# Quantised cross-attention product with residual, then a masked codebook feed-forward layer

A Trainium2 kernel in raw Bass, and a series of changes to it. Each change is traced through the code, then its result is given.

Sixteen 128-row tiles of `x` are normalised and quantised to 8 bits, turned on the tensor engine, and multiplied with the quantised context `q2` into four PSUM banks. The vector engine adds the residual into `x1`, whose second normalisation `x2` is turned and kept as a high and a low part in `xT`, scored against centroids and spilled to DRAM. A second phase multiplies the spilled tiles by weights built from codebooks and one-hot codes, masks the result and adds it to the spilled `x1`. Several SBUF regions serve more than one purpose: `r_ctx`, `r_xT` and `r_x1` hold setup data first and tiles later. Each engine runs its own program, and counted semaphores order every hand-over.

## The inputs

The reference program's inputs, by name, type and shape:

~~~text
x: float32 [2, 1024, 2048]
ctx_4096: float32 [2, 2048, 2048]
L0_xattn_x1_scale: float32 [1]
L0_xattn_x1_zp: float32 [1]
L0_xattn_x2_scale: float32 [1]
L0_xattn_x2_zp: float32 [1]
L0_ffn_codebooks: float32 [32, 128, 64]
L0_ffn_bias: float32 [2048]
L0_ffn_ln_weight: float32 [32]
L0_ffn_codes: int32 [32, 2048]
L0_ffn_centroids: int32 [32, 32]
~~~

## The kernel

This version passes the check below. Parts that the changes do not touch are left out, as marked.

~~~python
from contextlib import ExitStack
import numpy as np
import concourse.bass as bass
from concourse import mybir
ALU = mybir.AluOpType
ACT = mybir.ActivationFunctionType
AX = mybir.AxisListType
F32 = mybir.dt.float32
F16 = mybir.dt.float16
U8 = mybir.dt.uint8
I32 = mybir.dt.int32
P = 128
NB = 512
EPS = 1e-5
X_SCALE = 256.0
W_TOP = 2.0 ** 14
TINY = 2.0 ** -100
def wait(engine, semaphore, value):
    if not (isinstance(value, int) and value <= 0):
        engine.wait_ge(semaphore, value)
class Tile:
    def __init__(self, t, half=None, odd=None):
        self.t = t
        self.half = t // 2 if half is None else half
        self.odd = t % 2 if odd is None else odd
def xattn_ffn(nc, x, ctx, s1, z1, s2, z2, codebooks, bias, lnw, codes, centroids, out):
    B, S, D = x.shape
    K, N = ctx.shape[1], ctx.shape[2]
    C, J, SUB = codebooks.shape
    O = codes.shape[1]
    NCL = centroids.shape[1]
    T = B * S // P
    TB = T // B
    KP = K // (2 * P)
    KT = D // P
    OB = O // NB
    G = KT // 4
# ... lines 38 to 41 left out
    x1_dram = nc.dram_tensor("x1_spill", [T, P, D], F32).ap()
    xT_dram = nc.dram_tensor("x2T_spill", [T + 1, P, D], F32).ap()
    codes_dram = nc.dram_tensor("codes_u8", [OB, C, NB], U8).ap()
    cent_dram = nc.dram_tensor("centroids_u8", [C, NCL], U8).ap()
    with ExitStack() as es:
        def sb(name, shape, dt):
            return es.enter_context(nc.sbuf_tensor(name, shape, dt))
        def sem(name):
            return es.enter_context(nc.semaphore(name))
# ... lines 51 to 73 left out
        c8 = r_big[:, KP * 2 * N:].bitcast(U8).rearrange("p (k e n) -> p k e n", k=KP, e=2)
        codes0 = r_big[:, 6 * 2 * N:8 * 2 * N].bitcast(U8)[:, 0:C * NB]
        xt = [r_x[:, 0:D], r_x[:, D:2 * D]]
        x1 = r_x1[:, :]
        x2 = r_x2[:, :]
        xT = r_xT[:, :].rearrange("p (v k t) -> p v k t", v=2, k=KT)
        stage = [r_ctx[:, h * N:(h + 1) * N].rearrange("p (e n) -> p e n", e=2) for h in range(2)]
        q1T = [r_q1T[:, h * K:(h + 1) * K] for h in range(2)]
        cb32 = r_x1[:, :].rearrange("p (c s) -> p c s", c=C)
        codes32 = r_xT[0:C, :].bitcast(I32)
        cent32 = r_ctx[0:C, 0:NCL].bitcast(I32)
        codes8 = r_q1T[0:C, K:K + O // 2].bitcast(U8)
        cent8 = stats2[0:C, :, :].rearrange("p a b -> p (a b)").bitcast(U8)[:, 0:NCL]
# ... lines 87 to 100 left out
        def col(i, n=1):
            return sv[:, i:i + n]
# ... lines 103 to 114 left out
        ps = es.enter_context(nc.psum_tensor("ps", [P, 8, NB], F32))
# ... lines 116 to 142 left out
        cw_ready = sem("cw_ready")
        hot0_ready = sem("hot0_ready")
        w0_built = sem("w0_built")
        w0_dve = sem("w0_drained_dve")
        w0_act = sem("w0_drained_act")
        x_loaded = [sem("x_loaded_even"), sem("x_loaded_odd")]
        ctx_loaded = [sem("ctx_loaded_left"), sem("ctx_loaded_right")]
        c8_ready = sem("c8_ready")
        q2_act = sem("q2_by_act")
        q2_dve = sem("q2_by_dve")
        q2_used = sem("q2_used")
        st1_done = sem("stats1_done")
        mv1_ready = sem("mv1_ready")
# ... lines 156 to 190 left out
        y_early = sem("y_biased_first_tiles")
        y_masked = sem("y_masked")
        out_ready = sem("out_ready")
        out_stored = [sem("out_stored_even"), sem("out_stored_odd")]
        block = es.enter_context(nc.Block())
        CHUNKS = [[0, 1, 2], [3, 4, 5], [6, 7, 8], [9, 10, 11], [12, 13], [14, 15], [], []]
        def q2_by_dve(k, h):
            return h == 0 or k >= 6
        def walk(engine, tile, first, last):
            pairs = (last - first + 1) // 2
            with engine.Fori(0, pairs) as i:
                tile(Tile(i * 2 + first, i + first // 2, first % 2))
                tile(Tile(i * 2 + (first + 1), i + (first + 1) // 2, (first + 1) % 2))
        @block.sync
        def _(sp):
            def load_x(t, h):
                cols = slice(h * D // 2, (h + 1) * D // 2)
                sp.dma_start(xt[t.odd][:, cols], x_v[t.t][:, cols]).then_inc(x_loaded[t.odd], 16)
            def load_ctx(b, k, h):
                wait(sp, c8_ready, (b * KP + k - 1) * 2 + h + 1)
                sp.dma_start(stage[h], ctx_v[b][k, h]).then_inc(ctx_loaded[h], 16)
            load_x(Tile(0), 0)
            load_x(Tile(0), 1)
            for c, src in ((s1_c, s1), (s2_c, s2), (z1_c, z1), (z2_c, z2), (lnw_b[:, :], lnw)):
                sp.dma_start(c, src.partition_broadcast(P)).then_inc(consts_loaded, 16)
            sp.dma_start(codes32, codes).then_inc(codes_loaded, 16)
            sp.dma_start(cent32, centroids).then_inc(cent_loaded, 16)
# ... lines 218 to 225 left out
            sp.wait_ge(cent_stored, 16)
            sp.dma_start(cent8_b, cent_dram.rearrange("c k -> (c k)").partition_broadcast(P)).then_inc(cent_b_loaded, 16)
            sp.wait_ge(codes_stored, 16)
            sp.dma_start(codes0, codes_dram[0].rearrange("c n -> (c n)").partition_broadcast(P)).then_inc(codes0_loaded, 16)
            for k in range(1, KP):
                load_ctx(0, k, 0)
                load_ctx(0, k, 1)
                if k == 3:
                    load_x(Tile(1), 0)
                    load_x(Tile(1), 1)
            def tile(t, more_ctx=False, more_x=True):
                if more_ctx:
                    load_ctx(1, t.t, 0)
                    load_ctx(1, t.t, 1)
                for h in range(2):
                    sp.wait_ge(x1_written, t.t * 4 + (2 * h + 2))
                    if more_x:
                        load_x(Tile(t.t + 2, t.half + 1, t.odd), h)
                    cols = slice(h * D // 2, (h + 1) * D // 2)
                    sp.dma_start(x1_dram[t.t][:, cols], x1[:, cols]).then_inc(x1_stored, 16)
                    if h == 0 and not (isinstance(t.t, int) and t.t == 0):
                        store_xT(t, -1)
            def load_xT(t):
                sp.dma_start(r_ctx[:, t.odd * D:(t.odd + 1) * D], xT_dram[t.t + 1]).then_inc(xT_loaded[t.odd], 16)
            def store_xT(t, d):
                sp.wait_ge(lo_ready, (t.t + d) * 4 + 4)
                sp.dma_start(xT_dram[t.t + (d + 1)], r_xT[:, :].bitcast(F32)).then_inc(xT_stored, 16)
            tile(Tile(0), more_ctx=True)
            walk(sp, lambda t: tile(t, more_ctx=True), 1, 6)
# ... lines 255 to 257 left out
            tile(Tile(13))
            sp.wait_ge(c8_ready, 2 * KP * B)
            sp.wait_ge(xT_stored, 16 * 13)
            load_xT(Tile(0))
# ... lines 262 to 264 left out
            store_xT(Tile(15), 0)
            sp.wait_ge(x1_stored, 32 * T)
            sp.wait_ge(x2_ready, T)
            sp.dma_start(bias_b, bias.partition_broadcast(P)).then_inc(bias_loaded, 16)
            sp.wait_ge(xT_stored, 16 * T)
            sp.wait_ge(score_done, T)
            def load_codes(g):
                odd = g.odd
                wait(sp, hot_ready, (g.t - 1) * 4)
                sp.dma_start(code_g[odd], codes_dram.rearrange("b (g c) n -> (b g) (c n)", c=8)[g.t + 4]
                             .partition_broadcast(P)).then_inc(group_loaded[odd], 16)
            def load_x1(t, stored, blocks):
                wait(sp, out_stored[t.odd], stored)
                sp.dma_start(xo[t.odd][:, 0:len(blocks) * NB],
                             x1_dram[t.t][:, blocks[0] * NB:(blocks[-1] + 1) * NB]).then_inc(xo_loaded[t.odd], 16)
            def step2(t, products, stored, blocks, group=None):
                if group is not None:
                    load_codes(group)
                sp.wait_ge(y_done, products)
                load_xT(t)
                load_x1(t, stored, blocks)
            def store(t, n_out, blocks):
                for n, ob in enumerate(blocks):
                    sp.wait_ge(out_ready, n_out + n + 1)
                    sp.dma_start(out_v[t.t][:, ob * NB:(ob + 1) * NB], xo[t.odd][:, n * NB:(n + 1) * NB]).then_inc(out_stored[t.odd], 16)
            load_codes(Tile(0))
            load_codes(Tile(1))
            load_x1(Tile(0), 0, [0])
            load_x1(Tile(1), 0, [0])
            sp.wait_ge(y_done, 1)
            load_xT(Tile(2))
            sp.wait_ge(y_done, 2)
            load_xT(Tile(3))
            for t in (2, 3):
                store(Tile(t - 2), t - 2, [0])
                load_x1(Tile(t), 16, [0])
            store(Tile(2), 2, [0])
            with sp.Fori(0, 5) as i:
                for j in range(2):
                    t = Tile(i * 2 + (4 + j), i + 2, j)
                    step2(t, t.t - 1, t.half * 16, [0], group=Tile(i * 2 + (2 + j), 0, j))
                    store(Tile(t.t - 1, 0, 1 - t.odd), t.t - 1, [0])
            for t in (14, 15):
                step2(Tile(t), t - 1, (t // 2) * 16, [0])
                store(Tile(t - 1), t - 1, [0])
            blocks = [1, 2, 3]
            step2(Tile(0), T - 1, 16 * 8, blocks)
            store(Tile(15), 15, [0])
            step2(Tile(1), T, 16 * 8, blocks)
            store(Tile(0), T, blocks)
            with sp.Fori(0, 7) as i:
                for j in range(2):
                    t = Tile(i * 2 + (2 + j), i + 1, j)
                    step2(t, t.t * 3 + (T - 3), t.half * 48 + 128, blocks)
                    store(Tile(t.t - 1, 0, 1 - t.odd), t.t * 3 + (T - 3), blocks)
            store(Tile(15), T + 45, blocks)
            for s in out_stored:
                sp.wait_ge(s, 16 * 8 * 4)
        @block.gpsimd
        def _(pool):
            nc.gpsimd.memset(id32[:, :], 0.0).then_inc(ids_cleared, 1)
            nc.gpsimd.memset(eps_c, EPS)
            nc.gpsimd.memset(mhalf, -0.5)
            nc.gpsimd.memset(half_c[:, :], -0.5)
            nc.gpsimd.memset(xs_pm[:, 0:1], X_SCALE)
            nc.gpsimd.memset(xs_pm[:, 1:2], -X_SCALE)
            nc.gpsimd.iota(lane, [[0, 1]], base=0, channel_multiplier=1,
                           allow_small_or_imprecise_dtypes=True).then_inc(pool_consts, 1)
            pool.wait_ge(ids_cleared, 1)
            nc.gpsimd.affine_select(out=id32[:, :], in_=id32[:, :], compare_op=ALU.not_equal, fill=1.0, base=0,
                                    pattern=[[-1, P]], channel_multiplier=1).then_inc(id32_ready, 1)
            pool.wait_ge(pool_consts, 1)
            def ln1(t):
                pool.wait_ge(mv1_ready, t.t + 1)
                nc.gpsimd.tensor_tensor(v1, mv1[:, 1:2], eps_c, ALU.add).then_inc(ln1_var, 1)
                pool.wait_ge(ln1_var, t.t + 1)
                nc.gpsimd.tensor_tensor(r1, v1, mhalf, ALU.pow).then_inc(ln1_rstd, 1)
                pool.wait_ge(ln1_rstd, t.t + 1)
                wait(pool, q1_ready, t.t)
                nc.gpsimd.tensor_tensor(ab1[:, 0:2], r1.to_broadcast([P, 2]), rs_pm, ALU.mult).then_inc(ln1_scale, 1)
                pool.wait_ge(ln1_scale, t.t + 1)
                nc.gpsimd.tensor_tensor(t1, mv1[:, 0:1], ab1[:, 1:2], ALU.mult).then_inc(ln1_prod, 1)
                pool.wait_ge(ln1_prod, t.t + 1)
                nc.gpsimd.tensor_tensor(ab1[:, 2:3], t1, z1_c, ALU.add).then_inc(ln1_ready, 1)
            def ln2(t):
                pool.wait_ge(mv2_ready, t.t + 1)
                nc.gpsimd.tensor_tensor(v2, mv2[:, 1:2], eps_c, ALU.add).then_inc(ln2_var, 1)
                pool.wait_ge(ln2_var, t.t + 1)
                nc.gpsimd.tensor_tensor(r2, v2, mhalf, ALU.pow).then_inc(ln2_rstd, 1)
                pool.wait_ge(ln2_rstd, t.t + 1)
                wait(pool, x2_ready, t.t)
                nc.gpsimd.tensor_tensor(ab2[:, 0:2], r2.to_broadcast([P, 2]), xs_pm, ALU.mult).then_inc(ln2_scale, 1)
                pool.wait_ge(ln2_scale, t.t + 1)
                nc.gpsimd.tensor_tensor(ab2[:, 2:3], mv2[:, 0:1], ab2[:, 1:2], ALU.mult).then_inc(ln2_ready, 1)
            pool.wait_ge(scalars, 4)
            ln1(Tile(0))
            pool.wait_ge(w_abs, 1)
            nc.gpsimd.partition_all_reduce(wmax, wpow[:, 0:1], P, bass.bass_isa.ReduceOp.max).then_inc(w_all, 1)
            def tile(t):
                ln1(Tile(t.t + 1))
                ln2(t)
            ln1(Tile(1))
            ln2(Tile(0))
            walk(pool, tile, 1, 6)
            tile(Tile(7))
            tile(Tile(8))
            walk(pool, tile, 9, 14)
            ln2(Tile(15))
            pool.wait_ge(soft_var, 1)
            nc.gpsimd.tensor_tensor(sm_col[2], sm_col[1], half_c[:, :], ALU.pow).then_inc(soft_rstd, 1)
            pool.wait_ge(masks_part, 1)
            nc.gpsimd.partition_all_reduce(cmask[:, :], lnw_b[:, :], P, bass.bass_isa.ReduceOp.max).then_inc(masks_ready, 1)
        @block.scalar
        def _(act):
            def quantise(t):
                act.wait_ge(x_loaded[t.odd], t.half * 32 + 32)
                act.wait_ge(ln1_ready, t.t + 1)
                wait(act, q1_turned, t.t)
                nc.scalar.activation(q1[:, :], xt[t.odd], ACT.Identity, bias=ab1[:, 2:3],
                                     scale=ab1[:, 0:1]).then_inc(q1_ready, 1)
            def drain_q1T(t):
                act.wait_ge(q1_turned, t.t + 1)
                wait(act, main_done, t.t * 4 - 4)
                nc.scalar.activation(q1T[t.odd], ps[:, 4, :].bitcast(U8), ACT.Identity, bias=nz1).then_inc(q1T_ready, 1)
            def normalise(t):
                act.wait_ge(ln2_ready, t.t + 1)
                nc.scalar.activation(x2, x1, ACT.Identity, bias=ab2[:, 2:3], scale=ab2[:, 0:1]).then_inc(x2_ready, 1)
            def drain_hi(t, g):
                act.wait_ge(x2_turned, t.t * 4 + (g + 1))
                if g == 0:
                    wait(act, xT_stored, t.t * 16)
                nc.scalar.activation(xT[:, 0, 4 * g:4 * g + 4, :], x_ps[g % 2].rearrange("p (k t) -> p k t", k=4),
                                     ACT.Copy).then_inc(hi_ready, 1)
            def widen(b, k, h):
                act.wait_ge(c8_ready, (b * KP + k) * 2 + h + 1)
                if b == 0 and k == 6 and h == 0:
                    act.wait_ge(hot0_ready, KT)
                if b == 1:
                    act.wait_ge(main_done, 4 * TB) if k == KP - 1 else act.wait_ge(q2_used, k + 1)
                cols = slice(h * N // 2, (h + 1) * N // 2)
                nc.scalar.activation(q2[:, k, :, cols], c8[:, k, :, cols], ACT.Identity, bias=nz2).then_inc(q2_act, 1)
            act.wait_ge(id32_ready, 1)
            nc.scalar.activation(id16[:, :], id32[:, :], ACT.Copy).then_inc(id16_ready, 1)
            act.wait_ge(scalars, 4)
            quantise(Tile(0))
            act.wait_ge(cbl_ready, 1)
            drain_q1T(Tile(0))
            act.wait_ge(cw_done, 1)
            nc.scalar.activation(cw[:, :, :], cw_ps, ACT.Copy).then_inc(cw_ready, 1)
            for k in range(KP):
                widen(0, k, 0)
                widen(0, k, 1)
                for w in CHUNKS[k]:
                    if w % 2:
                        act.wait_ge(w0_built, w + 1)
                        nc.scalar.activation(w0[:, w, :, :], w_ps[1], ACT.Copy).then_inc(w0_act, 1)
                if k == 5:
                    quantise(Tile(1))
                if k == 6:
                    act.wait_ge(codes_stored, 16)
                    act.wait_ge(cw_done, 1)
                    drain_q1T(Tile(1))
            def tile(t, last=False):
                before = Tile(t.t - 1, None if isinstance(t.t, int) else 0, 1 - t.odd)
                normalise(before)
                drain_hi(before, 0)
                drain_hi(before, 1)
                if not last:
                    quantise(Tile(t.t + 1, t.half + t.odd, 1 - t.odd))
                drain_hi(before, 2)
                drain_hi(before, 3)
                if not last:
                    drain_q1T(Tile(t.t + 1, t.half + t.odd, 1 - t.odd))
            tile(Tile(1))
            walk(act, tile, 2, 5)
            tile(Tile(6))
            mine = [(k, h) for k in range(KP) for h in range(2) if not q2_by_dve(k, h)]
            normalise(Tile(6))
            widen(1, *mine[0])
            drain_hi(Tile(6), 0)
            drain_hi(Tile(6), 1)
            widen(1, *mine[1])
# ... lines 447 to 458 left out
            for g in range(G):
                drain_hi(Tile(15), g)
            act.wait_ge(soft_shifted, 1)
            nc.scalar.activation(sm[0], sm[1], ACT.Exp).then_inc(soft_exp, 1)
        @block.tensor
        def _(pe):
            def turn_q1(t):
                pe.wait_ge(q1_ready, t.t + 1)
                wait(pe, q1T_ready, t.t)
                pairs = q1[:, :].bitcast(F16)
                for k in range(KP):
                    mm = pe.transpose(q_ps[:, k, :], pairs[:, k * P:(k + 1) * P], id16[:, :])
                mm.then_inc(q1_turned, 1)
            def turn_x2(t, g):
                if g == 0:
                    pe.wait_ge(x2_ready, t.t + 1)
                if g >= 2:
                    pe.wait_ge(lo_ready, t.t * 4 + (g - 1))
                for k in range(4):
                    mm = pe.transpose(x_ps[g % 2][:, k * P:(k + 1) * P],
                                      x2[:, (4 * g + k) * P:(4 * g + k + 1) * P], id32[:, :])
                mm.then_inc(x2_turned, 1)
            def score(t):
                pe.wait_ge(lo_ready, t.t * 4 + 4)
                for k in range(KT):
                    pe.matmul(s_ps[:, 0:2 * NCL], xT[:, 0, k, :], cw[:, k, :], start=(k == 0), stop=False)
                for k in range(KT):
                    mm = pe.matmul(s_ps[:, 0:NCL], xT[:, 1, k, :], cw[:, k, 0:NCL], start=False, stop=(k == KT - 1))
                mm.then_inc(score_done, 1)
            def product(t, k, e, n):
                lhs = q1T[t.odd].rearrange("p (k t e) -> p k t e", k=KP, e=2)
                return pe.matmul(ps[:, n, :], lhs[:, k, :, e], q2[:, k, e, n * NB:(n + 1) * NB],
                                 start=(k == 0 and e == 0), stop=(k == KP - 1 and e == 1))
            def tile(t, last=False):
                before = Tile(t.t - 1, 0, 1 - t.odd)
                pe.wait_ge(q1T_ready, t.t + 1)
                for n in range(4):
                    wait(pe, x1_written, t.t * 4 + (n - 3))
                    for k in range(KP):
                        if (n, k) == (1, 5):
                            turn_x2(before, 0)
                            turn_x2(before, 1)
                        if (n, k) == (2, 4):
                            turn_x2(before, 2)
                            turn_x2(before, 3)
                        if (n, k) == (3, 2) and not last:
                            turn_q1(Tile(t.t + 1, 0, 1 - t.odd))
                        if (n, k) == (3, 6):
                            score(before)
                        for e in range(2):
                            mm = product(t, k, e, n)
                    mm.then_inc(main_done, 1)
            def tile_by_pairs(t, between, ready):
                pe.wait_ge(q1T_ready, t.t + 1)
                for k in range(KP):
                    between(k)
                    for h in range(2):
                        ready(k, h)
                        for e in range(2):
                            for n in (2 * h, 2 * h + 1):
                                if k == 0 and e == 0:
                                    wait(pe, x1_written, t.t * 4 + (n - 3))
                                mm = product(t, k, e, n)
                                if k == KP - 1 and e == 1:
# ... lines 523 to 525 left out
            def build(w, c, banks, one_hot, signal):
                for v, cb in ((0, cbh), (1, cbl)):
                    for e in range(2):
                        mm = pe.matmul(banks[e * SUB:(e + 1) * SUB, v, :], cb[:, 2 * c + e, :],
                                       one_hot[:, e * NB:(e + 1) * NB], start=True, stop=True)
                mm.then_inc(signal, 1)
# ... lines 532 to 559 left out
            def between_7(k):
                if k == 4:
                    turn_x2(Tile(6), 0)
                    turn_x2(Tile(6), 1)
                if k == 6:
                    turn_x2(Tile(6), 2)
                    turn_x2(Tile(6), 3)
                if k == 7:
                    turn_q1(Tile(8))
            tile_by_pairs(Tile(7), between_7, lambda k, h: None)
            score(Tile(6))
            def between_8(k):
                if k == 4:
                    turn_x2(Tile(7), 0)
                    turn_x2(Tile(7), 1)
                if k == 6:
                    turn_x2(Tile(7), 2)
                    turn_x2(Tile(7), 3)
                if k == 7:
                    turn_q1(Tile(9))
            def ready_8(k, h):
                all_ = [(a, b) for a in range(k + 1) for b in range(2) if (a, b) <= (k, h)]
                if q2_by_dve(k, h):
                    pe.wait_ge(q2_dve, sum(q2_by_dve(*a) for a in all_))
                else:
                    pe.wait_ge(q2_act, 2 * KP + sum(not q2_by_dve(*a) for a in all_))
# ... lines 586 to 589 left out
            def y_block(xin, w, bank, before_k=None):
                for k in range(KT):
                    if before_k is not None:
                        before_k(k)
                    pe.matmul(ps[:, bank, :], xin[:, 0, k, :], w(k, 0), start=(k == 0), stop=False)
                    pe.matmul(ps[:, bank, :], xin[:, 0, k, :], w(k, 1), start=False, stop=False)
                    mm = pe.matmul(ps[:, bank, :], xin[:, 1, k, :], w(k, 0), start=False, stop=(k == KT - 1))
                mm.then_inc(y_done, 1)
            def w0_part(k, v):
                return w0[:, k, v, :]
            def last_of_phase1(k):
                if k == 8:
                    turn_x2(Tile(15), 0)
                    turn_x2(Tile(15), 1)
                if k == 11:
                    turn_x2(Tile(15), 2)
                    turn_x2(Tile(15), 3)
                if k == 14:
                    score(Tile(15))
            pe.wait_ge(xT_loaded[0], 16)
            pe.wait_ge(x1_written, 4 * T - 1)
            y_block(xTin[0], w0_part, 2, last_of_phase1)
            pe.wait_ge(xT_loaded[1], 16)
            pe.wait_ge(x1_written, 4 * T)
            y_block(xTin[1], w0_part, 3)
            pe.wait_ge(score_kept, T)
            with pe.Fori(0, 3) as i:
                for j in range(4):
                    t = Tile(i * 4 + (2 + j), i * 2 + (2 + j) // 2, j % 2)
                    pe.wait_ge(xT_loaded[t.odd], t.half * 16 + 16)
                    pe.wait_ge(y_biased, t.t - 1)
                    def between(k, i=i, j=j):
                        if k < 6 or k % 3:
                            return
                        c = k // 3 - 2
                        pe.wait_ge(hot_ready, i * 16 + (4 * j + c + 1))
                        pe.wait_ge(w_drained, i * 16 + (4 * j + c + 1))
                        build(None, 4 * j + c, w_ps[c % 2], hot[c % 2], w_built)
                    y_block(xTin[t.odd], w0_part, t.odd, between)
            for t in (Tile(14), Tile(15)):
                pe.wait_ge(xT_loaded[t.odd], 16 * 8)
                pe.wait_ge(y_biased, t.t - 1)
                y_block(xTin[t.odd], w0_part, t.odd)
            pe.wait_ge(w_drained, 2 + 3 * KT)
            with pe.Fori(0, T // 2) as i:
                for j in range(2):
                    pe.wait_ge(xT_loaded[j], i * 16 + 16 * 9)
                    for n in range(3):
                        m = 3 * j + n
                        pe.wait_ge(y_biased, i * 6 + (T + m - 1))
                        y_block(xTin[j], lambda k, v, n=n: w123[:, n * KT + k, v * NB:(v + 1) * NB], m % 2)
        @block.vector
        def _(dve):
            def bn1(t):
                dve.wait_ge(x_loaded[t.odd], t.half * 32 + 32)
                for n in range(4):
                    bn = nc.vector.bn_stats(stats1[:, n, :], xt[t.odd][:, n * NB:(n + 1) * NB])
                bn.then_inc(st1_done, 1)
                dve.wait_ge(st1_done, t.t + 1)
                nc.vector.memset(fence, 0.0)
                nc.vector.bn_aggr(mv1, stats1[:, :, :]).then_inc(mv1_ready, 1)
            def quantise_ctx(b, k, h):
                dve.wait_ge(ctx_loaded[h], (b * KP + k) * 16 + 16)
                if b == 1:
                    dve.wait_ge(q2_act, k * 2 + (h + 1))
                slot = c8[:, k, :, :] if isinstance(k, int) else c8[:, bass.ds(k, 1), :, :].rearrange("p a e n -> p (a e) n")
                nc.vector.tensor_scalar(slot[:, :, h * N // 2:(h + 1) * N // 2], stage[h], rs[:, 1:2], z2_c,
                                        ALU.mult, ALU.add).then_inc(c8_ready, 1)
            def residual(t, n):
                cols = slice(n * NB, (n + 1) * NB)
                dve.wait_ge(main_done, t.t * 4 + (n + 1))
                if n == 0:
                    wait(dve, x1_stored, t.t * 32)
                    wait(dve, x2_ready, t.t)
                nc.vector.scalar_tensor_tensor(x1[:, cols], ps[:, n, :], ss, xt[t.odd][:, cols],
                                               ALU.mult, ALU.add).then_inc(x1_written, 1)
                dve.wait_ge(x1_written, t.t * 4 + (n + 1))
                bn = nc.vector.bn_stats(stats2[:, n, :], x1[:, cols])
                if n == 3:
                    bn.then_inc(st2_done, 1)
                    dve.wait_ge(st2_done, t.t + 1)
                    nc.vector.memset(fence, 0.0)
                    nc.vector.bn_aggr(mv2, stats2[:, :, :]).then_inc(mv2_ready, 1)
            def drain_lo(t, g):
                dve.wait_ge(hi_ready, t.t * 4 + (g + 1))
                nc.vector.tensor_tensor(xT[:, 1, 4 * g:4 * g + 4, :], x_ps[g % 2].rearrange("p (k t) -> p k t", k=4),
                                        xT[:, 0, 4 * g:4 * g + 4, :], ALU.subtract).then_inc(lo_ready, 1)
            def keep_score(t):
                dve.wait_ge(score_done, t.t + 1)
                nc.vector.tensor_copy(score_lo[:, :], s_ps[:, NCL:2 * NCL]).then_inc(score_lo_out, 1)
                dve.wait_ge(score_lo_out, t.t + 1)
                where = scores[:, t.t, :] if isinstance(t.t, int) else scores[:, bass.ds(t.t, 1), :].rearrange("p a k -> p (a k)")
                nc.vector.tensor_tensor(where, s_ps[:, 0:NCL], score_lo[:, :], ALU.add).then_inc(score_kept, 1)
            dve.wait_ge(consts_loaded, 16 * 5)
            nc.vector.reciprocal(rs, sv[:, 0:2]).then_inc(scalars, 1)
            nc.vector.tensor_tensor(ss, s1_c, s2_c, ALU.mult)
            nc.vector.tensor_scalar(sv[:, 7:9], sv[:, 2:4], -1.0, None, ALU.mult).then_inc(scalars, 1)
            dve.wait_ge(scalars, 2)
            nc.vector.tensor_copy(rs_pm[:, 0:1], rs[:, 0:1]).then_inc(scalars, 1)
            nc.vector.tensor_scalar(rs_pm[:, 1:2], rs[:, 0:1], -1.0, None, ALU.mult).then_inc(scalars, 1)
            dve.wait_ge(codes_loaded, 16)
            nc.vector.tensor_copy(codes8, codes32).then_inc(codes8_ready, 1)
# ... lines 692 to 704 left out
            dve.wait_ge(w_scaled, 3)
            nc.vector.tensor_scalar(wscale, wpow[:, 1:2], W_TOP, None, ALU.mult).then_inc(w_scaled, 1)
            dve.wait_ge(w_scaled, 4)
            nc.vector.tensor_scalar(cbh[:, :, :], cb32, wscale, None, ALU.mult).then_inc(cbh_ready, 1)
            dve.wait_ge(cbh_ready, 1)
            nc.vector.scalar_tensor_tensor(cbl[:, :, :].rearrange("p c s -> p (c s)"), r_x1[:, :], wscale,
                                           cbh[:, :, :].rearrange("p c s -> p (c s)"),
                                           ALU.mult, ALU.subtract).then_inc(cbl_ready, 1)
            dve.wait_ge(cent_b_loaded, 16)
            dve.wait_ge(pool_consts, 1)
            nc.vector.tensor_scalar(cent_hot, cent8_b, lane, None, ALU.is_equal).then_inc(cent_hot_ready, 1)
            for k in range(KP):
                quantise_ctx(0, k, 0)
                quantise_ctx(0, k, 1)
                for w in CHUNKS[k]:
                    dve.wait_ge(codes0_loaded, 16)
                    wait(dve, w0_built, w - 1)
                    nc.vector.tensor_scalar(hot0[w % 2], codes0[:, 2 * w * NB:(2 * w + 2) * NB], lane, None,
                                            ALU.is_equal).then_inc(hot0_ready, 1)
                    if w >= 1 and w % 2:
                        drain_w0 = w - 1
                        dve.wait_ge(w0_built, drain_w0 + 1)
                        nc.vector.tensor_copy(w0[:, drain_w0, :, :], w_ps[0]).then_inc(w0_dve, 1)
                if k == 5:
                    bn1(Tile(1))
            for n in range(4):
                residual(Tile(0), n)
            quantise_ctx(1, 0, 0)
            quantise_ctx(1, 0, 1)
            def tile(t, more_ctx=False, last=False):
                before = Tile(t.t - 1, 0, 1 - t.odd)
                residual(t, 0)
                if not last:
                    bn1(Tile(t.t + 1, t.half + t.odd, 1 - t.odd))
                drain_lo(before, 0)
                drain_lo(before, 1)
                if more_ctx:
                    quantise_ctx(1, t.t, 0)
                residual(t, 1)
                drain_lo(before, 2)
                drain_lo(before, 3)
                if more_ctx:
                    quantise_ctx(1, t.t, 1)
                residual(t, 2)
                keep_score(before)
                residual(t, 3)
            def widen(k, h):
                dve.wait_ge(c8_ready, (KP + k) * 2 + h + 1)
                dve.wait_ge(main_done, 4 * TB) if k == KP - 1 else dve.wait_ge(q2_used, k + 1)
                cols = slice(h * N // 2, (h + 1) * N // 2)
                nc.vector.tensor_scalar(q2[:, k, :, cols], c8[:, k, :, cols], nz2, None, ALU.add).then_inc(q2_dve, 1)
            walk(dve, lambda t: tile(t, more_ctx=True), 1, 6)
            bn1(Tile(8))
# ... lines 758 to 789 left out
            def link(ins):
                step[0] += 1
                ins.then_inc(soft, 1)
                dve.wait_ge(soft, step[0])
            def over(c):
                return c.unsqueeze(2).to_broadcast([P, T, NCL])
# ... lines 796 to 801 left out
            link(nc.vector.tensor_reduce(sm_col[0], sm[2], AX.X, ALU.add))
            nc.vector.tensor_scalar(sm_col[1], sm_col[0], 1.0 / NCL, EPS, ALU.mult, ALU.add).then_inc(soft_var, 1)
            dve.wait_ge(soft_rstd, 1)
            link(nc.vector.tensor_tensor(sm[2], sm[1], over(sm_col[2]), ALU.mult))
# ... lines 806 to 810 left out
            link(nc.vector.tensor_scalar(sm_col[0], sm_col[0], 0.5, None, ALU.mult))
            link(nc.vector.tensor_tensor(sm[1], sm[0], over(sm_col[0]), ALU.is_gt))
            nc.vector.tensor_reduce(tmask[:, :], sm[1], AX.X, ALU.max)
            nc.vector.tensor_reduce(lnw_b[:, :], sm[1].rearrange("p t k -> p k t"), AX.X, ALU.max).then_inc(masks_part, 1)
            dve.wait_ge(bias_loaded, 16)
            dve.wait_ge(masks_ready, 1)
            def finish(t, n_done, ob, n, bank, early=False):
                cols = slice(n * NB, (n + 1) * NB)
                token = tmask[:, t.t:t.t + 1] if isinstance(t.t, int) else tmask[:, bass.ds(t.t, 1)]
                kc = NCL // OB
                dve.wait_ge(y_done, n_done + 1)
                nc.vector.scalar_tensor_tensor(y_u, ps[:, bank, :], winv, bias_b[:, ob * NB:(ob + 1) * NB],
                                               ALU.mult, ALU.add).then_inc(y_early if early else y_biased, 1)
                dve.wait_ge(y_early if early else y_biased, n_done + 1)
                nc.vector.scalar_tensor_tensor(
                    y_v.rearrange("p (k o) -> p k o", k=kc), y_u.rearrange("p (k o) -> p k o", k=kc), token,
                    cmask[:, ob * kc:(ob + 1) * kc].unsqueeze(2).to_broadcast([P, kc, NB // kc]),
                    ALU.mult, ALU.mult).then_inc(y_masked, 1)
                dve.wait_ge(y_masked, n_done + 1)
                return xo[t.odd][:, cols]
            def write(t, n_done, loaded, where):
                dve.wait_ge(xo_loaded[t.odd], loaded)
                nc.vector.tensor_tensor(where, y_v, where, ALU.add).then_inc(out_ready, 1)
            for t in (Tile(0), Tile(1)):
                write(t, t.t, 16, finish(t, t.t, 0, 0, 2 + t.odd, early=True))
            with dve.Fori(0, 3) as i:
                for j in range(4):
                    odd = j % 2
                    dve.wait_ge(group_loaded[odd], i * 32 + (j // 2 * 16 + 16))
                    for c in range(6):
                        if c < 4:
                            if not c < 2:
                                dve.wait_ge(w_built, i * 16 + (4 * j + c - 1))
                            nc.vector.tensor_scalar(hot[c % 2], code_g[odd][:, 2 * c * NB:(2 * c + 2) * NB], lane,
                                                    None, ALU.is_equal).then_inc(hot_ready, 1)
                        if c >= 2:
                            w = 4 * j + c - 2
                            dve.wait_ge(w_built, i * 16 + (w + 1))
                            nc.vector.tensor_scalar(
                                w123[:, bass.ds(i * 16 + w, 1), :].rearrange("p a n -> p (a n)"),
                                w_ps[(c - 2) % 2].rearrange("p a n -> p (a n)"), 1.0, None,
                                ALU.mult).then_inc(w_drained, 1)
                    t = Tile(i * 4 + (2 + j), i * 2 + (2 + j) // 2, odd)
                    where = finish(t, t.t, 0, 0, odd)
                    write(t, t.t, t.half * 16 + 16, where)
            for t in (Tile(14), Tile(15)):
                write(t, t.t, 16 * 8, finish(t, t.t, 0, 0, t.odd))
            with dve.Fori(0, T // 2) as i:
                for j in range(2):
                    t = Tile(i * 2 + j, i, j)
                    for n in range(3):
                        m = 3 * j + n
                        where = finish(t, i * 6 + (T + m), n + 1, n, m % 2)
                        write(t, i * 6 + (T + m), i * 16 + 16 * 9, where)
_INS = ["x", "ctx_4096", "L0_xattn_x1_scale", "L0_xattn_x1_zp", "L0_xattn_x2_scale", "L0_xattn_x2_zp",
        "L0_ffn_codebooks", "L0_ffn_bias", "L0_ffn_ln_weight", "L0_ffn_codes", "L0_ffn_centroids"]
def kernel(**inputs):
# ... lines 868 to 871 left out
    for name in _INS:
        a = np.ascontiguousarray(inputs[name])
        arrays[f"in_{name}"] = a
        args.append(nc.dram_tensor(f"in_{name}", a.shape, mybir.dt.from_np(a.dtype), kind="ExternalInput").ap())
    shape = np.shape(inputs["x"])
    args.append(nc.dram_tensor("out_0", shape, F32, kind="ExternalOutput").ap())
# ... lines 878 to 881 left out
~~~

## The check

Each version is built for the chip and then run in the instruction-level simulator with its race detector on. The run must end, and the outputs must be finite and agree with the reference within bounds. A version can fail by a data race (a PSUM bank conflict among them), a semaphore race, a deadlock, NaN or inf, wrong values, a read of memory that it has not written, or a refusal by the build. The simulator fills memory that was never written with NaN and refuses most reads of bytes that still belong to an earlier tile.

## Change 1, to the kernel above

~~~diff
--- before.py
+++ after.py
@@ -814,14 +814,17 @@
             nc.vector.tensor_reduce(lnw_b[:, :], sm[1].rearrange("p t k -> p k t"), AX.X, ALU.max).then_inc(masks_part, 1)
             dve.wait_ge(bias_loaded, 16)
             dve.wait_ge(masks_ready, 1)
-            def finish(t, n_done, ob, n, bank, early=False):
+            nc.vector.memset(fence, 0.0).then_inc(w_drained, 2)
+            dve.wait_ge(w_drained, 2)
+            nc.vector.memset(fence, 0.0).then_inc(y_biased, 1)
+            def finish(t, n_done, ob, n, bank, first=False):
                 cols = slice(n * NB, (n + 1) * NB)
                 token = tmask[:, t.t:t.t + 1] if isinstance(t.t, int) else tmask[:, bass.ds(t.t, 1)]
                 kc = NCL // OB
                 dve.wait_ge(y_done, n_done + 1)
                 nc.vector.scalar_tensor_tensor(y_u, ps[:, bank, :], winv, bias_b[:, ob * NB:(ob + 1) * NB],
-                                               ALU.mult, ALU.add).then_inc(y_early if early else y_biased, 1)
-                dve.wait_ge(y_early if early else y_biased, n_done + 1)
+                                               ALU.mult, ALU.add).then_inc(y_biased, 1)
+                dve.wait_ge(y_biased, n_done + 2)
                 nc.vector.scalar_tensor_tensor(
                     y_v.rearrange("p (k o) -> p k o", k=kc), y_u.rearrange("p (k o) -> p k o", k=kc), token,
                     cmask[:, ob * kc:(ob + 1) * kc].unsqueeze(2).to_broadcast([P, kc, NB // kc]),
@@ -831,8 +834,6 @@
             def write(t, n_done, loaded, where):
                 dve.wait_ge(xo_loaded[t.odd], loaded)
                 nc.vector.tensor_tensor(where, y_v, where, ALU.add).then_inc(out_ready, 1)
-            for t in (Tile(0), Tile(1)):
-                write(t, t.t, 16, finish(t, t.t, 0, 0, 2 + t.odd, early=True))
             with dve.Fori(0, 3) as i:
                 for j in range(4):
                     odd = j % 2
@@ -850,11 +851,14 @@
                                 w123[:, bass.ds(i * 16 + w, 1), :].rearrange("p a n -> p (a n)"),
                                 w_ps[(c - 2) % 2].rearrange("p a n -> p (a n)"), 1.0, None,
                                 ALU.mult).then_inc(w_drained, 1)
-                    t = Tile(i * 4 + (2 + j), i * 2 + (2 + j) // 2, odd)
+                    t = Tile(i * 4 + j, i * 2 + j // 2, odd)
                     where = finish(t, t.t, 0, 0, odd)
                     write(t, t.t, t.half * 16 + 16, where)
-            for t in (Tile(14), Tile(15)):
-                write(t, t.t, 16 * 8, finish(t, t.t, 0, 0, t.odd))
+            with dve.Fori(0, 2) as i:
+                for j in range(2):
+                    t = Tile(i * 2 + (12 + j), i + 6, j)
+                    where = finish(t, t.t, 0, 0, j)
+                    write(t, t.t, t.half * 16 + 16, where)
             with dve.Fori(0, T // 2) as i:
                 for j in range(2):
                     t = Tile(i * 2 + j, i, j)
~~~

The change moves tiles 0 and 1 into the vector engine's main loop, regroups the later tiles, and adds memsets that increment `w_drained` and `y_biased`. Two things are to be checked: whether `finish` reads each tile from the PSUM bank that `y_block` filled, with `y_biased` guarding its reuse, and whether `load_codes` can issue each group without a `store` waiting on a tile that needs that group.

`y_block(xTin[0], w0_part, 2, last_of_phase1)` and `y_block(xTin[1], w0_part, 3)` put tiles 0 and 1 into banks 2 and 3. The new loop calls `finish(t, t.t, 0, 0, odd)`, which reads banks 0 and 1, so the first place breaks.

The sync engine runs `store(Tile(2), 2, [0])`, a wait for `out_ready` 3, before it loads group 2. Tile 2 now comes at `j == 2`, behind a wait for `group_loaded[0]` 32, while group 0 gave 16. Each side waits for the other.

Both faults lie behind the new memsets of `fence`, which the vector engine meets first. Between the two stands `dve.wait_ge(w_drained, 2)`. In the passing kernel `between` needs `w_drained` 1 and 2 before the first two builds, while the first drain needs a build, and the closing wait is `2 + 3 * KT`, 50, against 48 drains. Two units are thus already there. The wait passes without the first memset, and the second write is unordered. Both store 0.0, so this place breaks only the detector's rule.

Verdict: it fails with a data race.

Result: the version failed with a data race.

~~~text
RaceCondition: Single-core race (core 0)
WRITE(sv) without proper synchronization with prior op WRITE(sv) which is DVE instruction #455, but this WRITE is only synchronized with DVE instructions through #454.
Prior Instruction I-4120 : DVE Memset out=[dt.float32@sv_set+31:[[32, 128], [1, 1]]] mode=Const constant=0  update:S[w_drained]+=2
Current Instruction I-4122 : DVE Memset wait:S[w_drained]>=2 out=[dt.float32@sv_set+31:[[32, 128], [1, 1]]] mode=Const constant=0  update:S[y_biased]++1
~~~

## Change 2, to the kernel above

~~~diff
--- before.py
+++ after.py
@@ -377,7 +377,7 @@
         @block.scalar
         def _(act):
             def quantise(t):
-                act.wait_ge(x_loaded[t.odd], t.half * 32 + 32)
+                act.wait_ge(x_loaded[t.odd], t.half * 16 + 16)
                 act.wait_ge(ln1_ready, t.t + 1)
                 wait(act, q1_turned, t.t)
                 nc.scalar.activation(q1[:, :], xt[t.odd], ACT.Identity, bias=ab1[:, 2:3],
@@ -388,10 +388,12 @@
                 nc.scalar.activation(q1T[t.odd], ps[:, 4, :].bitcast(U8), ACT.Identity, bias=nz1).then_inc(q1T_ready, 1)
             def normalise(t):
                 act.wait_ge(ln2_ready, t.t + 1)
+                wait(act, x2_turned, t.t * 4)
                 nc.scalar.activation(x2, x1, ACT.Identity, bias=ab2[:, 2:3], scale=ab2[:, 0:1]).then_inc(x2_ready, 1)
             def drain_hi(t, g):
                 act.wait_ge(x2_turned, t.t * 4 + (g + 1))
                 if g == 0:
+                    wait(act, score_done, t.t)
                     wait(act, xT_stored, t.t * 16)
                 nc.scalar.activation(xT[:, 0, 4 * g:4 * g + 4, :], x_ps[g % 2].rearrange("p (k t) -> p k t", k=4),
                                      ACT.Copy).then_inc(hi_ready, 1)
@@ -435,9 +437,7 @@
                 drain_hi(before, 3)
                 if not last:
                     drain_q1T(Tile(t.t + 1, t.half + t.odd, 1 - t.odd))
-            tile(Tile(1))
-            walk(act, tile, 2, 5)
-            tile(Tile(6))
+            walk(act, tile, 1, 6)
             mine = [(k, h) for k in range(KP) for h in range(2) if not q2_by_dve(k, h)]
             normalise(Tile(6))
             widen(1, *mine[0])
~~~

The change lowers the `x_loaded` count in `quantise`, adds waits on `x2_turned` and `score_done` in `normalise` and `drain_hi`, and folds tiles 1 to 6 into one `walk`. Two things are to be checked: whether both halves of `xt` have landed whenever `quantise` reads it, and whether `walk(act, tile, 1, 6)` keeps the tile order and indices with every wait value reachable.

Each tile brings two loads, 32 counts, to `x_loaded[t.odd]`, so `t.half * 16 + 16` covers only part of them. The next line of `quantise` waits for `ln1_ready` at `t.t + 1`. `ln1(t)` gives that count after `mv1_ready`, and `bn1(t)` gives `mv1_ready` after its own wait for `t.half * 32 + 32`. Through that chain both halves of `xt` have landed before the activation reads them.

`walk(act, tile, 1, 6)` makes three trips, over tiles 1 and 2, 3 and 4, 5 and 6, with halves `i` and `i + 1`, equal to `t // 2`. `before` gets half 0, but `normalise` and `drain_hi` use only `t.t`. For tile 1, whose `before` is tile 0, their added values are 0, which any count meets.

`normalise(t)` asks for `x2_turned` at `t.t * 4`, the value that group 3 of the previous tile's `drain_hi` already waited for. `drain_hi(t, 0)` asks for `score_done` at `t.t`. `score` of the previous tile is issued before `turn_x2(t, 0)`, and the Trainium skill's TensorE page says matmuls complete in program order, so the `x2_turned` wait above already implies it.

Verdict: it passes the check.

Result: the version passed the check.

## Change 3, to the kernel above

~~~diff
--- before.py
+++ after.py
@@ -268,54 +268,46 @@
             sp.dma_start(bias_b, bias.partition_broadcast(P)).then_inc(bias_loaded, 16)
             sp.wait_ge(xT_stored, 16 * T)
             sp.wait_ge(score_done, T)
-            def load_codes(g):
-                odd = g.odd
-                wait(sp, hot_ready, (g.t - 1) * 4)
-                sp.dma_start(code_g[odd], codes_dram.rearrange("b (g c) n -> (b g) (c n)", c=8)[g.t + 4]
-                             .partition_broadcast(P)).then_inc(group_loaded[odd], 16)
-            def load_x1(t, stored, blocks):
-                wait(sp, out_stored[t.odd], stored)
-                sp.dma_start(xo[t.odd][:, 0:len(blocks) * NB],
-                             x1_dram[t.t][:, blocks[0] * NB:(blocks[-1] + 1) * NB]).then_inc(xo_loaded[t.odd], 16)
-            def step2(t, products, stored, blocks, group=None):
+            def step2(t, n_use, blocks, group=None, first=False, prev=True):
+                w = len(blocks) * NB
                 if group is not None:
-                    load_codes(group)
-                sp.wait_ge(y_done, products)
-                load_xT(t)
-                load_x1(t, stored, blocks)
+                    wait(sp, hot_ready, (group - 1) * 4)
+                    sp.dma_start(code_g[t.odd], codes_dram.rearrange("b (g c) n -> (b g) (c n)", c=8)[group + 4]
+                                 .partition_broadcast(P)).then_inc(group_loaded[t.odd], 16)
+                if not first:
+                    wait(sp, y_done, n_use[0])
+                    sp.dma_start(r_ctx[:, t.odd * D:(t.odd + 1) * D], xT_dram[t.t + 1]).then_inc(xT_loaded[t.odd], 16)
+                wait(sp, out_stored[t.odd], n_use[1])
+                sp.dma_start(xo[t.odd][:, 0:w], x1_dram[t.t][:, blocks[0] * NB:(blocks[-1] + 1) * NB]).then_inc(xo_loaded[t.odd], 16)
             def store(t, n_out, blocks):
                 for n, ob in enumerate(blocks):
                     sp.wait_ge(out_ready, n_out + n + 1)
                     sp.dma_start(out_v[t.t][:, ob * NB:(ob + 1) * NB], xo[t.odd][:, n * NB:(n + 1) * NB]).then_inc(out_stored[t.odd], 16)
-            load_codes(Tile(0))
-            load_codes(Tile(1))
-            load_x1(Tile(0), 0, [0])
-            load_x1(Tile(1), 0, [0])
-            sp.wait_ge(y_done, 1)
-            load_xT(Tile(2))
-            sp.wait_ge(y_done, 2)
-            load_xT(Tile(3))
+            step2(Tile(0), (0, 0), [0], group=0, first=True)
+            step2(Tile(1), (0, 0), [0], group=1)
+            store(Tile(0), 0, [0])
             for t in (2, 3):
-                store(Tile(t - 2), t - 2, [0])
-                load_x1(Tile(t), 16, [0])
-            store(Tile(2), 2, [0])
-            with sp.Fori(0, 5) as i:
+                step2(Tile(t), (t - 1, 16 * (t // 2)), [0], group=t)
+                store(Tile(t - 1), t - 1, [0])
+            with sp.Fori(0, 2) as i:
+                for j in range(4):
+                    t = Tile(i * 4 + (4 + j), i * 2 + (4 + j) // 2, j % 2)
+                    step2(t, (t.t - 1, t.half * 16), [0], group=t.t)
+                    store(Tile(t.t - 1, 0, 1 - t.odd), t.t - 1, [0])
+            with sp.Fori(0, 2) as i:
                 for j in range(2):
-                    t = Tile(i * 2 + (4 + j), i + 2, j)
-                    step2(t, t.t - 1, t.half * 16, [0], group=Tile(i * 2 + (2 + j), 0, j))
+                    t = Tile(i * 2 + (12 + j), i + (12 + j) // 2, j % 2)
+                    step2(t, (t.t - 1, t.half * 16), [0])
                     store(Tile(t.t - 1, 0, 1 - t.odd), t.t - 1, [0])
-            for t in (14, 15):
-                step2(Tile(t), t - 1, (t // 2) * 16, [0])
-                store(Tile(t - 1), t - 1, [0])
             blocks = [1, 2, 3]
-            step2(Tile(0), T - 1, 16 * 8, blocks)
+            step2(Tile(0), (T - 1, 16 * 8), blocks)
             store(Tile(15), 15, [0])
-            step2(Tile(1), T, 16 * 8, blocks)
+            step2(Tile(1), (T, 16 * 8), blocks)
             store(Tile(0), T, blocks)
             with sp.Fori(0, 7) as i:
                 for j in range(2):
                     t = Tile(i * 2 + (2 + j), i + 1, j)
-                    step2(t, t.t * 3 + (T - 3), t.half * 48 + 128, blocks)
+                    step2(t, (t.t * 3 + (T - 3), t.half * 48 + 128), blocks)
                     store(Tile(t.t - 1, 0, 1 - t.odd), t.t * 3 + (T - 3), blocks)
             store(Tile(15), T + 45, blocks)
             for s in out_stored:
~~~

The change folds `load_codes`, `load_xT` and `load_x1` into one `step2` on the sync engine and reorders the calls for the first block's tiles. Two things are to be checked: whether each tile's load into `r_ctx` is issued once, so that `xT_loaded` counts match the tensor engine's waits, and whether each `hot_ready` wait in `step2` can be met before the loads queued behind it.

`load_xT(Tile(3))`, the kernel's first step-2 load into the odd half of `r_ctx`, stands behind `y_done` 2, and tile 1's product needs `xT_loaded[1]` at 16. The passing kernel has therefore loaded tile 1 before this sequence. `step2(Tile(1), (0, 0), [0], group=1)` leaves `first` False and issues that load again. Its waits are `hot_ready` 0 and `y_done` 0, and `wait` drops both. The tensor engine, let through by the earlier load, reads that half in the 48 matmuls of `y_block(xTin[1], w0_part, 3)`, and no line orders the second write after them. The bytes are equal, but `xT_loaded[1]` then reaches 32, tile 3's count, without tile 3.

`step2` for tile 2 waits for `hot_ready` 4 ahead of its own load. The third `hot` needs `w_built` 1, that `build` sits inside tile 2's `y_block`, and this needs `xT_loaded[0]` 32, the load behind the wait. That circle closes as well, but tile 1's repeated load is issued earlier, so the race on `r_ctx` comes first.

Verdict: it fails with a data race.

Result: the version failed with a data race.

~~~text
RaceCondition: Single-core race (core 0)
WRITE(r_ctx) without proper synchronization with prior op READ(r_ctx) which is PE instruction #2098, but this WRITE is only synchronized with PE instructions through #2090. The current op is SDMA packets on HWDGE queue of SP (qSPDynamicHW) engines 0,1,2,3,4,5,6,7,8,9,10,11,12,13,14,15 (#130 on engine 0).
Prior Instruction I-2659 :  PE Matmult out=[dt.float32@ps_set+1536:[[4096, 128], [1, 512]]] in=[dt.float16@w0_set+512:[[16384, 128], [1, 512]], dt.float16@r_ctx_set+4096:[[8192, 128], [1, 128]]] start_tensor_calc=False stop_tensor_calc=False tile_size=(128, 128) tile_position=(0, 0) 
[cut]
~~~

## Change 4, to the kernel above

~~~diff
--- before.py
+++ after.py
@@ -636,12 +636,12 @@
                     pe.wait_ge(xT_loaded[j], i * 16 + 16 * 9)
                     for n in range(3):
                         m = 3 * j + n
-                        pe.wait_ge(y_biased, i * 6 + (T + m - 1))
+                        pe.wait_ge(y_biased, i * 6 + (T + m))
                         y_block(xTin[j], lambda k, v, n=n: w123[:, n * KT + k, v * NB:(v + 1) * NB], m % 2)
         @block.vector
         def _(dve):
             def bn1(t):
-                dve.wait_ge(x_loaded[t.odd], t.half * 32 + 32)
+                dve.wait_ge(x_loaded[t.odd], t.half * 16 + 16)
                 for n in range(4):
                     bn = nc.vector.bn_stats(stats1[:, n, :], xt[t.odd][:, n * NB:(n + 1) * NB])
                 bn.then_inc(st1_done, 1)
@@ -659,7 +659,7 @@
                 cols = slice(n * NB, (n + 1) * NB)
                 dve.wait_ge(main_done, t.t * 4 + (n + 1))
                 if n == 0:
-                    wait(dve, x1_stored, t.t * 32)
+                    wait(dve, x1_stored, t.t * 16)
                     wait(dve, x2_ready, t.t)
                 nc.vector.scalar_tensor_tensor(x1[:, cols], ps[:, n, :], ss, xt[t.odd][:, cols],
                                                ALU.mult, ALU.add).then_inc(x1_written, 1)
~~~

The change raises the tensor engine's `y_biased` wait in the last loop by one, and lowers the `x_loaded` count in `bn1` and the `x1_stored` count in `residual`. Two things are to be checked: whether both halves of `xt` have landed before `bn1` reads all four column blocks, and whether both stores of the previous tile's `x1` have finished before `residual` overwrites it.

`bn1` reads four 512-column blocks, and `load_x` adds 16 to `x_loaded` for each of two halves. `bn1(Tile(1))` is still covered: it follows `quantise_ctx(0, 5, 1)`, whose context load is issued after both halves, and the Trainium skill's DMA page has an increment land after every earlier write of its engine. `bn1(Tile(2))` waits for `1 * 16 + 16`, 32, which tile 0's loads already gave, and the lowered `x1_stored` wait in front of it does not cover tile 2's second load. This place breaks, but in `tile` it stands behind `residual(t, 0)`.

The sync engine stores `x1` in two halves, for tile 0 after `x1_written` 2 and 4, and each store adds 16 to `x1_stored`. It does not wait for the first store to complete before it issues the second. `residual(Tile(1), 0)` now waits for `1 * 16` out of 32.

That page warns that two DMAs in flight on one semaphore fill each other's count. A count of 16 therefore names neither store: the wait can pass on either increment, and on the first one the other half of `x1` may still be being read while `residual` goes on to overwrite it.

Verdict: it fails with a semaphore race.

Result: the version failed with a semaphore race.

~~~text
SemaphoreRace: DVE (I-3589) waits for semaphore $153 x1_stored >= 16, which can be met by SP (I-108) (incremented it to 16) and also by SP (I-111) (incremented it to 32): on hardware the wait may pass after either.
~~~
